# A change to a kernel

A Trainium2 kernel in raw Bass. Each change is traced through the code before it is run; then its result is given, and at the end why.

## The inputs

From the reference program:

~~~python
kernel_name = 'mk_xattn_ffn_d2_seqx_r4_8f4743'
~~~

The reference program's inputs, by name, type and shape:

~~~text
x: float32 [4, 1024, 256]
ctx_1024: float32 [4, 77, 256]
mask_BxSxS2_ik0: int32 [4, 1024, 77]
L0_xattn_Wq: float32 [256, 256]
L0_xattn_bq: float32 [256]
L0_xattn_Wk: float32 [256, 256]
L0_xattn_bk: float32 [256]
L0_xattn_Wv: float32 [256, 256]
L0_xattn_bv: float32 [256]
L0_xattn_Wo: float32 [256, 256]
L0_xattn_bo: float32 [256]
L0_ffn_W1: float32 [256, 1024]
L0_ffn_b1: float32 [1024]
L0_ffn_quantum_phases: float32 [1024]
L0_ffn_quantum_weights_real: float32 [1024]
L0_ffn_quantum_weights_imag: float32 [1024]
L0_ffn_W2: float32 [1024, 256]
L0_ffn_b2: float32 [256]
L1_xattn_W_kv: float32 [256, 512]
L1_xattn_b_kv: float32 [512]
L1_xattn_W_q: float32 [256, 256]
L1_xattn_b_q: float32 [256]
L1_xattn_W_o: float32 [256, 256]
L1_xattn_b_o: float32 [256]
L1_ffn_w_gate: float32 [704, 256]
L1_ffn_w_up: float32 [704, 256]
L1_ffn_w_down: float32 [256, 704]
~~~

## The kernel

This version passes the check below. Parts that the changes do not touch are left out, as marked.

~~~python
from contextlib import ExitStack
import concourse.bass as bass
from concourse import mybir
P = 128
ALU = mybir.AluOpType
ACT = mybir.ActivationFunctionType
AX = mybir.AxisListType
# ... lines 8 to 13 stand in the diff
KC = D // P
R = S // P
T = B * R
HK = H * KV
NCH = -(-HK // P)
HKP = NCH * P
CH = [c * P // KV for c in range(NCH)]
NJ = 3
VW = HD + 1
QB = 16
NF1 = -(-FF1 // P)
# ... lines 25 to 30 left out
GU_COLS = 2 * NF1 * D
W4_COLS = GU_COLS + KC * NF1 * P
W4_PIECES = 8
PIECE = W4_COLS // W4_PIECES
PB = PIECE // QB
C_BQ, C_BK, C_BV, C_B1, C_TH, C_WR, C_WI, C_END = 0, 4, 8, 12, 20, 28, 36, 44
def valid(t, n=T):
    return not isinstance(t, int) or 0 <= t < n
def wait(eng, sem, count):
    if not isinstance(count, int) or count > 0:
        eng.wait_ge(sem, count)
# ... lines 42 to 52 left out
def build(nc, x_in, ctx_in, mask_in, att0_in, att1_in, w1_in, w2_in, w4_in, cols_in, rows_in,
          blockmask_in, headmask_in, ident_in, out):
    with ExitStack() as ctx:
        def sb(name, shape, dt=F32):
            return ctx.enter_context(nc.sbuf_tensor(name, shape, dt))
        def sem(name):
            return ctx.enter_context(nc.semaphore(name))
        x = sb("x", [P, T, D])
        ident = sb("ident", [P, P])
        identb = sb("identb", [P, P], BF16)
        keyident = sb("keyident", [KV, 6 * KV], BF16)
        cols = sb("cols", [P, C_END])
        rows = sb("rows", [P, 3, D])
        blockmask = sb("blockmask", [P, NCH * NJ])
        headmask = sb("headmask", [P, 8])
        ctxc = sb("ctxc", [P, KC, B, 3 * KV])
        kT = sb("kT", [P, KC, B * KV])
        wat = [sb(f"wat{l}", [P, KC, 4 * D + HD]) for l in range(2)]
        kblk = sb("kblk", [P, B, KC, 8 * KV])
        vblk = sb("vblk", [P, B, NCH * NJ * VW])
# ... lines 73 to 86 stand in the diff
        in_x0, in_x, in_w1, in_mask, in_ffn, in_w4 = (
            sem(n) for n in ("in_x0", "in_x", "in_w1", "in_mask", "in_ffn", "in_w4"))
        w4_max, w4_scale, w4_inv, w4_scaled, w4_val, w4_exp, w4_pow, w4_sum, w4_round, w4_done = (
# ... lines 90 to 106 stand in the diff
            for k in range(KC):
                mm = nc.tensor.matmul(self.psK[h][:, 0:B * KV], wat[:, k, D + h * P:D + (h + 1) * P],
                                      ctxc[:, k, :, 0:KV], start=(k == 0), stop=(k == KC - 1))
            mm.then_inc(self.k_mm, 1)
        for k in range(KC):
            mm = nc.tensor.matmul(self.psB[:, 0:D],
                                  cols[:, C_BV + 2 * l + k:C_BV + 2 * l + k + 1].broadcast_to([P, P]),
                                  wat[:, k, 2 * D:3 * D], start=(k == 0), stop=(k == KC - 1))
        mm.then_inc(self.bias_mm, 1)
        for b in range(B):
            if b >= 2:
                pe.wait_ge(self.vblk_done, b - 1)
            for c in range(NCH):
                off, v0 = (c * P) % KV, 3 * D + CH[c] * HD
                for k in range(KC):
                    mm = nc.tensor.matmul(self.psV[b % 2][:, c * NJ * HD:(c + 1) * NJ * HD],
                                          ctxc[:, k, b, off:off + P], wat[:, k, v0:v0 + NJ * HD],
                                          start=(k == 0), stop=(k == KC - 1))
            mm.then_inc(self.v_mm, 1)
    def on_scalar(self, act):
        for h in range(KC):
            act.wait_ge(self.k_mm, h + 1)
            self.nc.scalar.activation(self.g["kT"][:, h, :], self.psK[h][:, 0:B * KV], ACT.Identity,
                                      bias=self.g["cols"][:, C_BK + 2 * self.l + h:C_BK + 2 * self.l + h + 1]
# ... lines 131 to 133 left out
        ve.tensor_tensor(self.g["kblk"][:, b, h, :].rearrange("p (n k) -> p n k", n=8),
                         self.g["kT"][:, h, b * KV:(b + 1) * KV].unsqueeze(1).broadcast_to([P, 8, KV]),
                         self.g["headmask"][:, :].unsqueeze(2).broadcast_to([P, 8, KV]),
                         ALU.mult).then_inc(self.kblk_done, 1)
# ... lines 138 to 140 left out
    def on_vector(self, dve):
# ... lines 142 to 149 left out
        for b in range(B):
# ... lines 151 to 154 left out
            nc.vector.tensor_tensor(vb[:, :, 0:HD],
                                    self.psV[b % 2][:, 0:NCH * NJ * HD].rearrange("p (n w) -> p n w", w=HD),
                                    g["blockmask"][:, :].unsqueeze(2).broadcast_to([P, NCH * NJ, HD]),
                                    ALU.mult).then_inc(self.vblk_done, 1)
def first_blocks(nc, sem, g):
    x, ident, identb, keyident, cols, wat = (g[n] for n in ("x", "ident", "identb", "keyident", "cols", "wat"))
    expo, coef, thb = g["expo"], g["coef"], g["thb"]
    with ExitStack() as ctx:
        def ps(name, shape, dt=F32):
            return ctx.enter_context(nc.psum_tensor(name, shape, dt))
        ang = ctx.enter_context(nc.sbuf_tensor("ang", [P, 4, 16], F32))
        blocks = ContextBlocks(nc, sem, g, 0, [ps(f"psK{h}", [P, 512]) for h in range(KC)],
                               [ps(f"psV{n}", [P, 512]) for n in range(2)], ps("psB", [P, 512]))
        in_const, in_ctx, in_w0, ang_link, ang_ready, sin_ready = (
            sem(n) for n in ("in_const", "in_ctx", "in_w0", "ang_link", "ang_ready", "sin_ready"))
        with nc.Block() as block:
            @block.sync
            def _(sp):
                ctx_in = g["ctx_in"].rearrange("(k p) (b n) -> k p b n", p=P, b=B)
                for rep in range(3):
                    for k in range(KC):
                        sp.dma_start(g["ctxc"][:, k, :, rep * KV:(rep + 1) * KV], ctx_in[k]).then_inc(in_ctx, 16)
                sp.dma_start(wat[0][:], g["att0_in"].rearrange("(k p) n -> p k n", p=P)).then_inc(in_w0, 16)
                xv = g["x_in"].rearrange("b (p r) d -> b p r d", r=R)
                sp.dma_start(x[:, 0:R, :], xv[0]).then_inc(g["in_x0"], 16)
# ... lines 180 to 187 stand in the diff
                                 g["mask_in"][b].rearrange("(p r) k -> p (r k)", r=R)).then_inc(g["in_mask"], 16)
                sp.dma_start(wat[1][:], g["att1_in"].rearrange("(k p) n -> p k n", p=P)).then_inc(g["in_w1"], 16)
            @block.tensor
            def _(pe):
                pe.wait_ge(in_ctx, 16 * 6)
                pe.wait_ge(in_const, 16 * 5)
                pe.wait_ge(in_w0, 16)
                blocks.on_tensor(pe)
            @block.scalar
            def _(act):
                for dst, src in ((cols, "cols_in"), (g["headmask"], "headmask_in"), (g["rows"], "rows_in"),
                                 (g["blockmask"], "blockmask_in"), (ident, "ident_in")):
                    act.dma_start(dst[:], g[src]).then_inc(in_const, 16)
# ... lines 201 to 205 left out
            def _(pool):
                nc.gpsimd.memset(expo[:, 0:1], -0.5)
                nc.gpsimd.memset(expo[:, 1:2], 1e-5)
                pool.wait_ge(in_const, 16 * 5)
                nc.gpsimd.tensor_copy(identb[:], ident[:])
# ... lines 211 to 214 left out
            def _(dve):
# ... lines 216 to 235 left out
                link(nc.vector.tensor_tensor(cs, ang[:, 3, 8:16], cols[:, C_WR:C_WR + 8], ALU.mult))
                link(nc.vector.tensor_tensor(sn, ang[:, 3, 0:8], cols[:, C_WI:C_WI + 8], ALU.mult))
                link(nc.vector.tensor_tensor(sn, sn, cs, ALU.add))
                link(nc.vector.scalar_tensor_tensor(coef[:], sn, 0.1, cols[:, C_WI:C_WI + 8], ALU.mult, ALU.mult))
                blocks.on_vector(dve)
def w4_scales(nc, dve, g, n):
    piece = g["w4"][:, n * PIECE:(n + 1) * PIECE].rearrange("p (b q) -> p b q", q=QB)
    sc, inv, neg = (g["w4scale"][:, j, n, :] for j in range(3))
    nc.vector.tensor_reduce(sc, piece, AX.X, ALU.max, apply_absolute_value=True).then_inc(g["w4_max"], 1)
    dve.wait_ge(g["w4_max"], n + 1)
    nc.vector.tensor_scalar(sc, sc, 1.0 / 6.0, 1e-12, ALU.mult, ALU.max).then_inc(g["w4_scale"], 1)
    dve.wait_ge(g["w4_scale"], n + 1)
    nc.vector.reciprocal(inv, sc).then_inc(g["w4_inv"], 1)
    nc.vector.tensor_scalar(neg, sc, -1.0, None, ALU.mult)
    dve.wait_ge(g["w4_inv"], n + 1)
    nc.vector.tensor_scalar(inv, inv, 1.0 - 2.0 ** -22, None, ALU.mult).then_inc(g["w4_scaled"], 1)
def w4_scale_up(nc, pool, g, n):
    piece = g["w4"][:, n * PIECE:(n + 1) * PIECE].rearrange("p (b q) -> p b q", q=QB)
    pool.wait_ge(g["w4_scaled"], n + 1)
# ... lines 255 to 270 stand in the diff
    nc.gpsimd.tensor_tensor(piece, w, piece, ALU.subtract).then_inc(g["w4_round"], 1)
    pool.wait_ge(g["w4_round"], n + 1)
    piece = piece.rearrange("p (b q) -> p b q", q=QB)
# ... lines 274 to 287 stand in the diff
        for m in range(2):
            for k in range(KC):
# ... lines 290 to 299 stand in the diff
                pe.wait_ge(g["in_w1"], 16)
                blocks.on_tensor(pe)
                for b in range(B):
                    if b >= 2:
                        pe.wait_ge(mb_done, b - 1)
                    for r in range(R):
                        t = b * R + r
                        mm = nc.tensor.transpose(psM[b % 2][:, r * P:(r + 1) * P], mb[:, t * KV:(t + 1) * KV],
                                                 identb[:])
                    mm.then_inc(mb_mm, 1)
                pe.wait_ge(blocks.kT_ready, KC)
                pe.wait_ge(blocks.bias_done, 1)
# ... lines 312 to 317 stand in the diff
            @block.scalar
            def _(act):
                blocks.on_scalar(act)
                for b in range(B):
                    act.wait_ge(mb_mm, b + 1)
# ... lines 323 to 335 stand in the diff
    wat, kblk, vblk = g["wat"][l], g["kblk"], g["vblk"]
    scale = float(HD) ** -0.5
    ROW = 2 * l
    with ExitStack() as ctx:
        def sb(name, shape, dt=F32):
            return ctx.enter_context(nc.sbuf_tensor(f"a{l}_{name}", shape, dt))
        def ps(name, shape, dt=F32):
            return ctx.enter_context(nc.psum_tensor(f"a{l}_{name}", shape, dt))
        def sm(name):
            return sem(f"a{l}_{name}")
        st = sb("st", [P, 2, 6])
        mv = sb("mv", [P, 2, 2])
        rstd = sb("rstd", [P, 2, 1])
        xhat = sb("xhat", [P, 2, D])
        xTs = sb("xTs", [P, 2, KC * P])
# ... lines 351 to 355 left out
        on = sb("on", [P, 2, D])
# ... lines 357 to 361 left out
        psY = ps("psY", [P, 512])
        pad_set, st_set, mv_ready, ve_set, rstd_ready, xhat_ready, bias_added = (sm(n) for n in (
            "pad_set", "st_set", "mv_ready", "ve_set", "rstd_ready", "xhat_ready", "bias_added"))
        xT_mm, xT_copied, q_mm, q_copied, score_mm, mx_set, shifted_ready, prob_mm, prob_ready = (sm(n) for n in (
            "xT_mm", "xT_copied", "q_mm", "q_copied", "score_mm", "mx_set", "shifted_ready", "prob_mm", "prob_ready"))
        pv_mm, rden_set, on_ready, oT_mm, oT_copied, y_mm, x_done = (sm(n) for n in (
            "pv_mm", "rden_set", "on_ready", "oT_mm", "oT_copied", "y_mm", "x_done"))
        FIRST, LAST, LOOP_FROM, LOOP_TO = -3, T + 2, 5, T - 3
# ... lines 370 to 558 left out
def ffn_sine(nc, sem, g):
    x, ident, cols, rows, expo = (g[n] for n in ("x", "ident", "cols", "rows", "expo"))
    w1, w2, coef, thb = g["w1"], g["w2"], g["coef"], g["thb"]
    G = 4
    NG = T // G
    NF = FF0 // P
    N = G * P
    AHEAD = 3
    with ExitStack() as ctx:
        def sb(name, shape, dt=F32):
            return ctx.enter_context(nc.sbuf_tensor(f"s_{name}", shape, dt))
        def ps(name, shape, dt=F32):
            return ctx.enter_context(nc.psum_tensor(f"s_{name}", shape, dt))
        def sm(name):
            return sem(f"s_{name}")
        st = sb("st", [P, G, 6])
        mv = sb("mv", [P, G, 2])
        rstd = sb("rstd", [P, G, 1])
        xhat = sb("xhat", [P, G, D])
        xTs = sb("xTs", [P, 2, KC, N])
# ... lines 579 to 582 left out
        hid = sb("hid", [P, 4, N])
        psH = [ps(f"psH{n}", [P, N]) for n in range(4)]
        psY = [ps(f"psY{n}", [P, 2, D]) for n in range(2)]
        psX = [ps(f"psX{n}", [P, G, P]) for n in range(KC)]
        st_set, mv_ready, ve_set, rstd_ready, xhat_ready, bias_added, xT_mm, xT_copied = (sm(n) for n in (
            "st_set", "mv_ready", "ve_set", "rstd_ready", "xhat_ready", "bias_added", "xT_mm", "xT_copied"))
        h_mm, arg_ready, turn_set, turns_set, red_set, red_ready, sine_ready, pre_ready, hid_ready = (
            sm(n) for n in ("h_mm", "arg_ready", "turn_set", "turns_set", "red_set", "red_ready", "sine_ready",
                            "pre_ready", "hid_ready"))
        hid_used, x_done = sm("hid_used"), sm("x_done")
        FIRST, LAST, LOOP_FROM, LOOP_TO = -1, NG + 1, 1, NG - 1
        def at(s, f):
            return s + f // NF, f % NF
        with nc.Block() as block:
            @block.vector
            def _(dve):
                def residual(s):
                    wait(dve, hid_used, NF * (s + 1))
                    wait(dve, bias_added, G * (s + 1))
                    for b in range(2):
                        xs = x[:, bass.ds(s * G + 2 * b, 2), :]
                        nc.vector.tensor_tensor(xs, xs, psY[b][:], ALU.add).then_inc(x_done, 1)
                def normalise(s, q):
                    t = s * G + q
                    wait(dve, rstd_ready, t + 1)
                    wait(dve, xT_mm, s)
                    nc.vector.tensor_scalar(xhat[:, q, :], x[:, t, :], mv[:, q, 0:1], rstd[:, q, :],
                                            ALU.subtract, ALU.mult).then_inc(xhat_ready, 1)
                def step(s, u):
# ... lines 612 to 623 stand in the diff
                            wait(dve, sine_ready, n + 1)
                            wait(dve, hid_ready, n - 1)
                            nc.vector.scalar_tensor_tensor(pre[:, f1 % 2, :], sine[:, f1 % 2, :],
                                                           coef[:, f1:f1 + 1], psH[f1 % 4][:], ALU.mult, ALU.add
                                                           ).then_inc(pre_ready, 1)
                        if f < 2 and valid(s + 1, NG):
                            for q in (2 * f, 2 * f + 1):
                                nc.vector.bn_stats(st[:, q, :], x[:, (s + 1) * G + q, :]).then_inc(st_set, 1)
                            wait(dve, st_set, (s + 1) * G + 2 * f + 2)
                        s2, f2 = at(s, f + AHEAD)
                        if valid(s2, NG):
# ... lines 635 to 637 left out
                            nc.vector.tensor_scalar(k, a, 1.0 / TWO_PI, MAGIC, ALU.mult, ALU.add
                                                    ).then_inc(turn_set, 1)
                            wait(dve, turn_set, n + 1)
                            nc.vector.tensor_scalar(k, k, MAGIC, -TWO_PI, ALU.subtract, ALU.mult
                                                    ).then_inc(turns_set, 1)
                            wait(dve, turns_set, n + 1)
                            nc.vector.tensor_tensor(a, a, k, ALU.add).then_inc(red_set, 1)
                            wait(dve, red_set, n + 1)
                            nc.vector.tensor_scalar(a, a, PI_IN, -PI_IN, ALU.min, ALU.max).then_inc(red_ready, 1)
                        if valid(s + 1, NG):
                            if f < 2:
                                for q in (2 * f, 2 * f + 1):
                                    nc.vector.bn_aggr(mv[:, q, :], st[:, q, :]).then_inc(mv_ready, 1)
# ... lines 651 to 653 left out
                run_steps(dve, step, FIRST, LAST, LOOP_FROM, LOOP_TO)
            @block.gpsimd
            def _(pool):
                def step(s, u):
                    if valid(s + 1, NG):
                        for q in range(G):
                            t = (s + 1) * G + q
                            wait(pool, mv_ready, t + 1)
                            nc.gpsimd.tensor_tensor(rstd[:, q, :], mv[:, q, 1:2], expo[:, 1:2], ALU.add).then_inc(ve_set, 1)
                            wait(pool, ve_set, t + 1)
                            nc.gpsimd.tensor_tensor(rstd[:, q, :], rstd[:, q, :], expo[:, 0:1], ALU.pow
                                                    ).then_inc(rstd_ready, 1)
                        for q in range(G):
                            t = (s + 1) * G + q
# ... lines 668 to 681 stand in the diff
                def step(s, u):
                    for f in range(NF):
                        if valid(s, NG):
                            n = NF * s + f
                            wait(act, pre_ready, n + 1)
                            wait(act, hid_used, n - 3)
                            nc.scalar.activation(hid[:, f % 4, :], pre[:, f % 2, :], ACT.Relu,
                                                 bias=cols[:, C_B1 + f:C_B1 + f + 1]).then_inc(hid_ready, 1)
                        s1, f1 = at(s, f + 1)
                        if valid(s1, NG):
# ... lines 692 to 696 left out
                        if f == 4 and valid(s + 1, NG):
                            wait(act, xT_mm, s + 2)
                            for k in range(KC):
                                last = nc.scalar.copy(xTs[:, 1 - u, k, :], psX[k][:].rearrange("p q n -> p (q n)"))
                            last.then_inc(xT_copied, 1)
                        s2, f2 = at(s, f + AHEAD)
                        if valid(s2, NG):
# ... lines 704 to 710 left out
            def _(pe):
                pe.wait_ge(g["in_ffn"], 32)
                def step(s, u):
                    for f in range(NF):
                        s2, f2 = at(s, f + AHEAD)
                        if valid(s2, NG):
                            n = NF * s2 + f2
                            if f2 == 0:
                                wait(pe, xT_copied, s2 + 1)
                            wait(pe, pre_ready, n - 3)
                            for k in range(KC):
                                mm = nc.tensor.matmul(psH[f2 % 4][:], w1[:, k, f2 * P:(f2 + 1) * P],
                                                      xTs[:, u if f + AHEAD < NF else 1 - u, k, :],
                                                      start=(k == 0), stop=(k == KC - 1))
                            mm.then_inc(h_mm, 1)
                        if valid(s, NG):
                            wait(pe, hid_ready, NF * s + f + 1)
                            for q in range(G):
                                if f == 0 and q % 2 == 0:
                                    wait(pe, x_done, 2 * (s - 1) + q // 2 + 1)
                                mm = nc.tensor.matmul(psY[q // 2][:, q % 2, :], hid[:, f % 4, q * P:(q + 1) * P],
                                                      w2[:, f, :], start=(f == 0 and q % 2 == 0),
                                                      stop=(f == NF - 1), skip_group_check=True)
                            mm.then_inc(hid_used, 1)
                        if f == 3 and valid(s + 1, NG):
                            wait(pe, xhat_ready, G * (s + 2))
                            for k in range(KC):
                                for q in range(G):
                                    mm = nc.tensor.transpose(psX[k][:, q, :], xhat[:, q, k * P:(k + 1) * P], ident[:])
# ... lines 740 to 746 stand in the diff
    with ExitStack() as ctx:
        def sb(name, shape, dt=F32):
            return ctx.enter_context(nc.sbuf_tensor(f"f_{name}", shape, dt))
        def ps(name, shape, dt=F32):
            return ctx.enter_context(nc.psum_tensor(f"f_{name}", shape, dt))
        def sm(name):
            return sem(f"f_{name}")
# ... lines 754 to 784 stand in the diff
            return ap.unsqueeze(2).broadcast_to([P, n, QB])
# ... lines 786 to 841 stand in the diff
                        wait(dve, quant["h"]["val_ready"], i - 1)
                        nc.vector.tensor_tensor(hid[:, u, :].rearrange("p (m n) -> p m n", m=2),
# ... lines 844 to 850 stand in the diff
            @block.gpsimd
            def _(pool):
                def scale_up(k, src, t, u):
                    q = quant[k]
                    wait(pool, q["scaled_ready"], t + 1)
                    nc.gpsimd.tensor_tensor(blocks(q["val"][:, u, :]), blocks(src), spread(q["inv"][:, u, :], q["n"]),
                                            ALU.mult).then_inc(q["val_ready"], 1)
                def scale_down(k, t, u, used, count):
                    q = quant[k]
                    wait(pool, q["round_ready"], t + 1)
                    wait(pool, used, count)
                    nc.gpsimd.tensor_tensor(blocks(q["res"][:, u, 0:q["n"] * QB]), blocks(q["val"][:, u, :]),
# ... lines 863 to 883 stand in the diff
                def step(i, u):
                    v = 1 - u
                    if valid(i):
                        wait(act, gu_mm, 2 * i + 1)
                        wait(act, hid_ready, i - 1)
                        nc.scalar.activation(silu[:, u, :].rearrange("p (m n) -> p m n", m=2), psG[:, :, 0:HALF],
                                             ACT.Silu).then_inc(silu_ready, 1)
                    if valid(i + 1):
# ... lines 892 to 898 stand in the diff
                            wait(act, hT_mm, 2 * t + n + 1)
                            if n == 0:
                                wait(act, y_mm, t - 1)
                            nc.scalar.copy(hTs[:, u, c0 * P:c1 * P], psT[n][:, 0:(c1 - c0) * P]
                                           ).then_inc(hT_copied, 1)
                run_steps(act, step, FIRST, LAST, LOOP_FROM, LOOP_TO)
            @block.tensor
            def _(pe):
# ... lines 907 to 929 stand in the diff
                        mm.then_inc(xT_mm, 1)
                    if valid(i - 2):
                        t = i - 2
                        wait(pe, pad_set, 2)
                        wait(pe, quant["h"]["res_ready"], t + 1)
                        for n, (c0, c1) in enumerate(HT):
                            wait(pe, hT_copied, 2 * (t - 1) + n + 1)
                            for c in range(c0, c1):
                                mm = nc.tensor.transpose(psT[n][:, (c - c0) * P:(c - c0 + 1) * P],
                                                         quant["h"]["res"][:, u, c * P:(c + 1) * P], ident[:])
                            mm.then_inc(hT_mm, 1)
                        wait(pe, x_done, t)
                        for n, (c0, c1) in enumerate(HT):
                            wait(pe, hT_copied, 2 * t + n + 1)
                            for c in range(c0, c1):
                                mm = nc.tensor.matmul(psY[:, 0:D], hTs[:, u, c * P:(c + 1) * P], wdT[:, c, :],
                                                      start=(c == 0), stop=(c == NF1 - 1))
                        mm.then_inc(y_mm, 1)
                run_steps(pe, step, FIRST, LAST, LOOP_FROM, LOOP_TO)
            @block.sync
            def _(sp):
                for t in range(0, T, OUT_TILES):
# ... lines 952 to 1009 left out
~~~

## The check

Each version is built for the chip and then run in the instruction-level simulator with its race detector on. The run must end, and the outputs must be finite and agree with the reference within bounds. A version can fail by a data race, a semaphore race, a deadlock, NaN or inf, wrong values, a read of memory that it has not written, or a refusal by the build. The simulator fills memory that was never written with NaN and refuses most reads of bytes that still belong to an earlier tile.

## Change 1, to the kernel above

~~~diff
--- before.py
+++ after.py
@@ -8,6 +8,7 @@
 F32 = mybir.dt.float32
 BF16 = mybir.dt.bfloat16
 I32 = mybir.dt.int32
+F32R = mybir.dt.float32r
 B, S, D, KV = 4, 1024, 256, 77
 H, HD = 16, 16
 FF0, FF1 = 1024, 704
@@ -73,14 +74,8 @@
         mask = sb("mask", [P, T * KV], I32)
         mb = sb("mb", [P, T * KV], BF16)
         mbT = sb("mbT", [KV, T * P], BF16)
-        wff = sb("wff", [P, KC * 2 * FF1 + NF1 * D])
-        w1 = wff[:, 0:KC * FF0].rearrange("p (k n) -> p k n", k=KC)
-        w2 = wff[:, KC * FF0:KC * FF0 + FF0 // P * D].rearrange("p (k n) -> p k n", k=FF0 // P)
-        wguT = wff[:, 0:KC * 2 * FF1].rearrange("p (k n) -> p k n", k=KC)
-        wdT = wff[:, KC * 2 * FF1:].rearrange("p (c n) -> p c n", c=NF1)
         w4 = sb("w4", [P, W4_COLS])
         w4scale = sb("w4scale", [P, 3, W4_PIECES, PB])
-        w4pow = sb("w4pow", [P, 2, PIECE])
         expo = sb("expo", [P, 2])
         coef = sb("coef", [P, 8])
         thb = sb("thb", [P, 8])
@@ -90,17 +85,23 @@
             sem(n) for n in ("w4_max", "w4_scale", "w4_inv", "w4_scaled", "w4_val", "w4_exp", "w4_pow", "w4_sum",
                              "w4_round", "w4_done"))
         g = locals()
-        first_blocks(nc, sem, g)
-        attention(nc, sem, 0, g)
-        ffn_sine(nc, sem, g)
+        with ExitStack() as early:
+            g["w1"] = early.enter_context(nc.sbuf_tensor("w1", [P, KC, FF0], F32))
+            g["w2"] = early.enter_context(nc.sbuf_tensor("w2", [P, FF0 // P, D], F32))
+            g["w4pow"] = early.enter_context(nc.sbuf_tensor("w4pow", [P, 4, PIECE], F32))
+            first_blocks(nc, sem, g)
+            attention(nc, sem, 0, g)
+            ffn_sine(nc, sem, g)
+        g["wgu"] = ctx.enter_context(nc.sbuf_tensor("wgu", [P, 2, KC, 2 * FF1], F32R))
+        g["wdT"] = ctx.enter_context(nc.sbuf_tensor("wdT", [P, NF1, D], F32))
         second_blocks(nc, sem, g)
         attention(nc, sem, 1, g)
         ffn_fp4(nc, sem, g)
 class ContextBlocks:
     def __init__(self, nc, sem, g, l, psK, psV, psB):
         self.nc, self.g, self.l, self.psK, self.psV, self.psB = nc, g, l, psK, psV, psB
-        for n in ("k_mm", "kT_ready", "kblk_done", "v_mm", "vblk_done", "bias_mm", "bias_done"):
-            self.__dict__[n] = sem(f"b{l}_{n}")
+        self.k_mm, self.kT_ready, self.kblk_done, self.v_mm, self.vblk_done, self.bias_mm, self.bias_done = (
+            sem(f"b{l}_{n}") for n in ("k_mm", "kT_ready", "kblk_done", "v_mm", "vblk_done", "bias_mm", "bias_done"))
     def on_tensor(self, pe):
         nc, l, ctxc, wat, cols = self.nc, self.l, self.g["ctxc"], self.g["wat"][self.l], self.g["cols"]
         for h in range(KC):
@@ -180,8 +181,8 @@
                 for b in range(1, B):
                     sp.dma_start(x[:, b * R:(b + 1) * R, :], xv[b]).then_inc(g["in_x"], 16)
                 w1v, w2v = (g[n].rearrange("(k p) n -> p k n", p=P) for n in ("w1_in", "w2_in"))
-                sp.dma_start(g["w1"], w1v).then_inc(g["in_ffn"], 16)
-                sp.dma_start(g["w2"], w2v).then_inc(g["in_ffn"], 16)
+                sp.dma_start(g["w1"][:], w1v).then_inc(g["in_ffn"], 16)
+                sp.dma_start(g["w2"][:], w2v).then_inc(g["in_ffn"], 16)
                 sp.dma_start(g["w4"][:], g["w4_in"]).then_inc(g["in_w4"], 16)
                 for b in range(B):
                     sp.dma_start(g["mask"][:, b * R * KV:(b + 1) * R * KV],
@@ -255,16 +256,16 @@
     nc.gpsimd.tensor_tensor(piece, piece, g["w4scale"][:, 1, n, :].unsqueeze(2).broadcast_to([P, PB, QB]),
                             ALU.mult).then_inc(g["w4_val"], 1)
 def w4_powers(nc, dve, g, n):
-    piece, w = g["w4"][:, n * PIECE:(n + 1) * PIECE], g["w4pow"][:, n % 2, :]
+    piece, w = g["w4"][:, n * PIECE:(n + 1) * PIECE], g["w4pow"][:, n % 4, :]
     dve.wait_ge(g["w4_val"], n + 1)
-    if n >= 2:
-        dve.wait_ge(g["w4_round"], n - 1)
+    if n >= 4:
+        dve.wait_ge(g["w4_round"], n - 3)
     nc.vector.tensor_scalar(w.bitcast(I32), piece.bitcast(I32), 0x7F800000, 0x00400000, ALU.bitwise_and,
                             ALU.bitwise_or).then_inc(g["w4_exp"], 1)
     dve.wait_ge(g["w4_exp"], n + 1)
     nc.vector.tensor_scalar(w, w, 1.5, 2.0 ** 22, ALU.max, ALU.mult).then_inc(g["w4_pow"], 1)
 def w4_rounding(nc, pool, g, n):
-    piece, w = g["w4"][:, n * PIECE:(n + 1) * PIECE], g["w4pow"][:, n % 2, :]
+    piece, w = g["w4"][:, n * PIECE:(n + 1) * PIECE], g["w4pow"][:, n % 4, :]
     pool.wait_ge(g["w4_pow"], n + 1)
     nc.gpsimd.tensor_tensor(piece, w, piece, ALU.add).then_inc(g["w4_sum"], 1)
     pool.wait_ge(g["w4_sum"], n + 1)
@@ -274,14 +275,14 @@
     nc.gpsimd.tensor_tensor(piece, piece, g["w4scale"][:, 2, n, :].unsqueeze(2).broadcast_to([P, PB, QB]),
                             ALU.mult).then_inc(g["w4_done"], 1)
 def second_blocks(nc, sem, g):
-    ident, identb, mb, mbT, w4, wguT, wdT = (g[n] for n in ("ident", "identb", "mb", "mbT", "w4", "wguT", "wdT"))
+    ident, identb, mb, mbT, w4, wgu, wdT = (g[n] for n in ("ident", "identb", "mb", "mbT", "w4", "wgu", "wdT"))
     with ExitStack() as ctx:
         def ps(name, shape, dt=F32):
             return ctx.enter_context(nc.psum_tensor("m_" + name, shape, dt))
         psX = [ps(f"psX{n}", [P, 512]) for n in range(4)]
         psM = [ps(f"psM{n}", [KV, 8 * P], BF16) for n in range(2)]
         blocks = ContextBlocks(nc, sem, g, 1, psX[0:2], [ps(f"psV{n}", [P, 512]) for n in range(2)], psX[2])
-        mb_mm, mb_done, w_mm, w_copied = sem("mb_mm"), sem("mb_done"), sem("w_mm"), sem("w_copied")
+        mb_mm, mb_done, w_mm, w_copied, w_low = (sem(n) for n in ("mb_mm", "mb_done", "w_mm", "w_copied", "w_low"))
         gu = w4[:, 0:GU_COLS].rearrange("p (m j k) -> p m j k", m=2, j=NF1)
         dn = w4[:, GU_COLS:].rearrange("p (j n) -> p j n", j=KC)
         groups = []
@@ -290,10 +291,11 @@
                 for j0 in (0, 3):
                     n = min(3 * P, FF1 - j0 * P)
                     groups.append(([gu[:, m, j, k * P:(k + 1) * P] for j in range(j0, j0 + 3)],
-                                   wguT[:, k, m * FF1 + j0 * P:m * FF1 + j0 * P + n], n))
+                                   [wgu[:, part, k, m * FF1 + j0 * P:m * FF1 + j0 * P + n] for part in range(2)],
+                                   n))
         for c in range(0, NF1, 2):
             groups.append(([dn[:, j, q * P:(q + 1) * P] for q in (c, c + 1) for j in range(KC)],
-                           wdT[:, c:c + 2, :].rearrange("p c n -> p (c n)"), 4 * P))
+                           [wdT[:, c:c + 2, :].rearrange("p c n -> p (c n)")], 4 * P))
         with nc.Block() as block:
             @block.tensor
             def _(pe):
@@ -312,6 +314,7 @@
                 for n, (srcs, _, _) in enumerate(groups):
                     if n >= 4:
                         pe.wait_ge(w_copied, n - 3)
+                        pe.wait_ge(w_low, n - 3)
                     for q, src in enumerate(srcs):
                         mm = nc.tensor.transpose(psX[n % 4][:, q * P:(q + 1) * P], src, ident[:])
                     mm.then_inc(w_mm, 1)
@@ -323,13 +326,18 @@
                     nc.scalar.copy(mbT[:, b * R * P:(b + 1) * R * P], psM[b % 2][:]).then_inc(mb_done, 1)
                 for n, (_, dst, cnt) in enumerate(groups):
                     act.wait_ge(w_mm, n + 1)
-                    nc.scalar.copy(dst, psX[n % 4][:, 0:cnt]).then_inc(w_copied, 1)
+                    nc.scalar.copy(dst[0], psX[n % 4][:, 0:cnt]).then_inc(w_copied, 1)
             @block.gpsimd
             def _(pool):
                 blocks.on_gpsimd(pool)
             @block.vector
             def _(dve):
                 blocks.on_vector(dve)
+                for n, (_, dst, cnt) in enumerate(groups):
+                    if len(dst) == 2:
+                        dve.wait_ge(w_copied, n + 1)
+                        nc.vector.tensor_tensor(dst[1], psX[n % 4][:, 0:cnt], dst[0].bitcast(F32), ALU.subtract
+                                                ).then_inc(w_low, 1)
 def attention(nc, sem, l, g):
     x, ident, keyident, mbT, cols, rows, expo = (
         g[n] for n in ("x", "ident", "keyident", "mbT", "cols", "rows", "expo"))
@@ -612,12 +620,14 @@
                     for f in range(NF):
                         if f == 0 and valid(s - 1, NG):
                             residual(s - 1)
+                        if isinstance(s, int) and s == -1 and f >= 4:
+                            if f == 4:
+                                dve.wait_ge(g["in_w4"], 16)
+                            w4_scales(nc, dve, g, 2 * (f - 4))
+                            w4_scales(nc, dve, g, 2 * (f - 4) + 1)
                         if isinstance(s, int) and s == 0:
-                            if f == 0:
-                                dve.wait_ge(g["in_w4"], 16)
-                            w4_scales(nc, dve, g, f)
-                        if isinstance(s, int) and s == NG - 1:
-                            w4_powers(nc, dve, g, f)
+                            for n in {3: (0, 1), 4: (2, 3), 5: (4,), 6: (5, 6), 7: (7,)}.get(f, ()):
+                                w4_powers(nc, dve, g, n)
                         s1, f1 = at(s, f + 1)
                         if valid(s1, NG):
                             n = NF * s1 + f1
@@ -668,14 +678,15 @@
                             wait(pool, xhat_ready, t + 1)
                             nc.gpsimd.tensor_tensor(x[:, t, :], x[:, t, :], rows[:, 1, :], ALU.add
                                                     ).then_inc(bias_added, 1)
+                    if isinstance(s, int) and s == -1:
+                        for n in range(W4_PIECES):
+                            w4_scale_up(nc, pool, g, n)
                     if isinstance(s, int) and s == 0:
                         for n in range(W4_PIECES):
-                            w4_scale_up(nc, pool, g, n)
+                            w4_rounding(nc, pool, g, n)
+                    if isinstance(s, int) and s == NG - 1:
                         pool.wait_ge(g["in_mask"], 16 * B)
                         nc.gpsimd.tensor_scalar(g["mb"][:], g["mask"][:], 0.0, MASKED, ALU.is_equal, ALU.mult)
-                    if isinstance(s, int) and s == NG - 1:
-                        for n in range(W4_PIECES):
-                            w4_rounding(nc, pool, g, n)
                 run_steps(pool, step, FIRST, LAST, LOOP_FROM, LOOP_TO)
             @block.scalar
             def _(act):
@@ -740,7 +751,7 @@
                             mm.then_inc(xT_mm, 1)
                 run_steps(pe, step, FIRST, LAST, LOOP_FROM, LOOP_TO)
 def ffn_fp4(nc, sem, g):
-    x, ident, expo, wguT, wdT, out = (g[n] for n in ("x", "ident", "expo", "wguT", "wdT", "out"))
+    x, ident, expo, wgu, wdT, out = (g[n] for n in ("x", "ident", "expo", "wgu", "wdT", "out"))
     NX, NH = D // QB, FF1 // QB
     HALF = FF1 // 2
     OUT_TILES = 4
@@ -754,31 +765,38 @@
         st = sb("st", [P, 2, 6])
         mv = sb("mv", [P, 2, 2])
         rstd = sb("rstd", [P, 2, 1])
+        shift = sb("shift", [P, 2, 1])
         xhat = sb("xhat", [P, 2, D])
-        xTs = sb("xTs", [P, 2, KC * P])
+        xTs = sb("xTs", [P, 2, 2, KC * P], F32R)
         silu = sb("silu", [P, 2, FF1])
         hid = sb("hid", [P, 2, FF1])
         hTs = sb("hTs", [P, 2, NF1 * P])
-        quant = {}
+        quant, taken = {}, 0
+        old = g["kblk"][:].rearrange("p b k n -> p (b k n)")
         for kind, n, pad in (("x", NX, D), ("h", NH, NF1 * P)):
-            quant[kind] = dict(n=n, val=sb(kind + "val", [P, 2, n * QB]), pow=sb(kind + "pow", [P, 2, n * QB]),
-                               res=sb(kind + "res", [P, 2, pad]), am=sb(kind + "am", [P, 2, n]),
-                               inv=sb(kind + "inv", [P, 2, n]), neg=sb(kind + "neg", [P, 2, n]),
+            quant[kind] = dict(n=n, am=sb(kind + "am", [P, 2, n]), inv=sb(kind + "inv", [P, 2, n]),
+                               neg=sb(kind + "neg", [P, 2, n]),
                                **{e: sm(f"{kind}_{e}") for e in (
                                    "am_set", "scale_set", "inv_set", "scaled_ready", "val_ready", "exp_set",
-                                   "pow_set", "sum_set", "round_ready", "res_ready")})
+                                   "pow_ready", "sum_set", "round_ready", "res_ready")})
+            for part, width in (("val", n * QB), ("pow", n * QB), ("res", pad)):
+                if kind == "x":
+                    quant[kind][part] = sb(kind + part, [P, 2, width])
+                else:
+                    quant[kind][part] = old[:, taken:taken + 2 * width].rearrange("p (u n) -> p u n", u=2)
+                    taken += 2 * width
         psG = ps("psG", [P, 2, 512])
         psU = ps("psU", [P, 2, 512])
         psT = [ps(f"psT{n}", [P, 512]) for n in range(2)]
         psX = ps("psX", [P, 512])
         psY = ps("psY", [P, 512])
         HT = [(0, 3), (3, 6)]
-        pad_set, st_set, mv_ready, ve_set, rstd_ready, xhat_ready = (sm(n) for n in (
-            "pad_set", "st_set", "mv_ready", "ve_set", "rstd_ready", "xhat_ready"))
-        xT_mm, xT_copied, gu_mm, silu_ready, hid_ready, hT_mm, hT_copied, y_mm, x_done, stored = (sm(n) for n in (
-            "xT_mm", "xT_copied", "gu_mm", "silu_ready", "hid_ready", "hT_mm", "hT_copied", "y_mm", "x_done",
-            "stored"))
-        FIRST, LAST, LOOP_FROM, LOOP_TO = -4, T + 2, 5, T - 5
+        pad_set, st_set, mv_ready, ve_set, rstd_ready, shift_ready, xhat_ready = (sm(n) for n in (
+            "pad_set", "st_set", "mv_ready", "ve_set", "rstd_ready", "shift_ready", "xhat_ready"))
+        xT_mm, xT_high, xT_low, gu_mm, silu_ready, hid_ready, hT_mm, hT_copied, y_mm, x_done, stored = (
+            sm(n) for n in ("xT_mm", "xT_high", "xT_low", "gu_mm", "silu_ready", "hid_ready", "hT_mm",
+                            "hT_copied", "y_mm", "x_done", "stored"))
+        FIRST, LAST, LOOP_FROM, LOOP_TO = -5, T + 2, 5, T - 5
         def blocks(ap):
             return ap.rearrange("p (b q) -> p b q", q=QB)
         def spread(ap, n):
@@ -786,56 +804,45 @@
         with nc.Block() as block:
             @block.vector
             def _(dve):
-                def scales(k, src, t, u):
+                def largest(k, src, t, u):
                     q = quant[k]
+                    wait(dve, q["res_ready"], t - 1)
                     nc.vector.tensor_reduce(q["am"][:, u, :], blocks(src), AX.X, ALU.max,
                                             apply_absolute_value=True).then_inc(q["am_set"], 1)
+                def scale(k, t, u):
+                    q = quant[k]
                     wait(dve, q["am_set"], t + 1)
                     nc.vector.tensor_scalar(q["am"][:, u, :], q["am"][:, u, :], 1.0 / 6.0, 1e-12, ALU.mult, ALU.max
                                             ).then_inc(q["scale_set"], 1)
+                def inverse(k, t, u):
+                    q = quant[k]
                     wait(dve, q["scale_set"], t + 1)
-                    wait(dve, q["res_ready"], t - 1)
                     nc.vector.reciprocal(q["inv"][:, u, :], q["am"][:, u, :]).then_inc(q["inv_set"], 1)
                     nc.vector.tensor_scalar(q["neg"][:, u, :], q["am"][:, u, :], -1.0, None, ALU.mult)
+                def lowered(k, t, u):
+                    q = quant[k]
                     wait(dve, q["inv_set"], t + 1)
                     nc.vector.tensor_scalar(q["inv"][:, u, :], q["inv"][:, u, :], 1.0 - 2.0 ** -22, None, ALU.mult
                                             ).then_inc(q["scaled_ready"], 1)
-                def rounding(k, t, u):
+                def exponents(k, t, u):
                     q = quant[k]
+                    wait(dve, q["val_ready"], t + 1)
+                    nc.vector.tensor_scalar(q["pow"][:, u, :].bitcast(I32), q["val"][:, u, :].bitcast(I32), 0x7F800000,
+                                            0x00400000, ALU.bitwise_and, ALU.bitwise_or).then_inc(q["exp_set"], 1)
+                def powers(k, t, u):
+                    q = quant[k]
+                    wait(dve, q["exp_set"], t + 1)
+                    nc.vector.tensor_scalar(q["pow"][:, u, :], q["pow"][:, u, :], 1.5, 2.0 ** 22, ALU.max, ALU.mult
+                                            ).then_inc(q["pow_ready"], 1)
+                def rounding(t, u):
+                    q = quant["h"]
                     v, w = q["val"][:, u, :], q["pow"][:, u, :]
-                    wait(dve, q["val_ready"], t + 1)
-                    nc.vector.tensor_scalar(w.bitcast(I32), v.bitcast(I32), 0x7F800000, 0x00400000,
-                                            ALU.bitwise_and, ALU.bitwise_or).then_inc(q["exp_set"], 1)
-                    wait(dve, q["exp_set"], t + 1)
-                    nc.vector.tensor_scalar(w, w, 1.5, 2.0 ** 22, ALU.max, ALU.mult).then_inc(q["pow_set"], 1)
-                    wait(dve, q["pow_set"], t + 1)
+                    wait(dve, q["pow_ready"], t + 1)
                     nc.vector.tensor_tensor(v, w, v, ALU.add).then_inc(q["sum_set"], 1)
                     wait(dve, q["sum_set"], t + 1)
                     nc.vector.tensor_tensor(v, w, v, ALU.subtract).then_inc(q["round_ready"], 1)
                 def step(i, u):
                     v = 1 - u
-                    if valid(i - 1):
-                        rounding("h", i - 1, v)
-                    if valid(i + 2):
-                        rounding("x", i + 2, u)
-                    if valid(i + 4):
-                        nc.vector.bn_stats(st[:, u, :], x[:, i + 4, :]).then_inc(st_set, 1)
-                        wait(dve, st_set, i + 5)
-                    if valid(i + 3):
-                        t = i + 3
-                        wait(dve, rstd_ready, t + 1)
-                        wait(dve, quant["x"]["val_ready"], t - 1)
-                        nc.vector.tensor_scalar(xhat[:, v, :], x[:, t, :], mv[:, v, 0:1], rstd[:, v, :],
-                                                ALU.subtract, ALU.mult).then_inc(xhat_ready, 1)
-                    if valid(i + 4):
-                        nc.vector.bn_aggr(mv[:, u, :], st[:, u, :]).then_inc(mv_ready, 1)
-                    if valid(i + 3):
-                        wait(dve, xhat_ready, i + 4)
-                        scales("x", xhat[:, v, :], i + 3, v)
-                    if valid(i - 2):
-                        t = i - 2
-                        wait(dve, y_mm, t + 1)
-                        nc.vector.tensor_tensor(x[:, t, :], x[:, t, :], psY[:, 0:D], ALU.add).then_inc(x_done, 1)
                     if valid(i):
                         wait(dve, silu_ready, i + 1)
                         wait(dve, gu_mm, 2 * i + 2)
@@ -844,7 +851,45 @@
                                                 silu[:, u, :].rearrange("p (m n) -> p m n", m=2),
                                                 psU[:, :, 0:HALF], ALU.mult).then_inc(hid_ready, 1)
                         wait(dve, hid_ready, i + 1)
-                        scales("h", hid[:, u, :], i, u)
+                        largest("h", hid[:, u, :], i, u)
+                    if valid(i - 2):
+                        wait(dve, y_mm, i - 1)
+                        nc.vector.tensor_tensor(x[:, i - 2, :], x[:, i - 2, :], psY[:, 0:D], ALU.add
+                                                ).then_inc(x_done, 1)
+                    if valid(i):
+                        scale("h", i, u)
+                    if valid(i + 5):
+                        nc.vector.bn_stats(st[:, v, :], x[:, i + 5, :]).then_inc(st_set, 1)
+                    if valid(i):
+                        inverse("h", i, u)
+                        lowered("h", i, u)
+                    if valid(i + 2):
+                        exponents("x", i + 2, u)
+                    if valid(i + 1):
+                        wait(dve, xT_high, i + 2)
+                        nc.vector.tensor_tensor(xTs[:, v, 1, :], psX[:, 0:KC * P], xTs[:, v, 0, :].bitcast(F32),
+                                                ALU.subtract).then_inc(xT_low, 1)
+                    if valid(i + 4):
+                        wait(dve, rstd_ready, i + 5)
+                        wait(dve, xhat_ready, i + 3)
+                        nc.vector.tensor_scalar(shift[:, u, :], mv[:, u, 0:1], rstd[:, u, :], -1.0, ALU.mult,
+                                                ALU.mult).then_inc(shift_ready, 1)
+                    if valid(i + 5):
+                        wait(dve, st_set, i + 6)
+                    if valid(i + 2):
+                        powers("x", i + 2, u)
+                    if valid(i + 5):
+                        nc.vector.bn_aggr(mv[:, v, :], st[:, v, :]).then_inc(mv_ready, 1)
+                    if valid(i + 3):
+                        wait(dve, xhat_ready, i + 4)
+                        largest("x", xhat[:, v, :], i + 3, v)
+                        scale("x", i + 3, v)
+                        inverse("x", i + 3, v)
+                        lowered("x", i + 3, v)
+                    if valid(i):
+                        exponents("h", i, u)
+                        powers("h", i, u)
+                        rounding(i, u)
                 for u in range(2):
                     nc.vector.memset(quant["h"]["res"][:, u, FF1:], 0.0).then_inc(pad_set, 1)
                 run_steps(dve, step, FIRST, LAST, LOOP_FROM, LOOP_TO)
@@ -863,21 +908,27 @@
                                             spread(q["neg"][:, u, :], q["n"]), ALU.mult).then_inc(q["res_ready"], 1)
                 def step(i, u):
                     v = 1 - u
-                    if valid(i - 1):
-                        scale_down("h", i - 1, v, hT_mm, 2 * (i - 2))
+                    if valid(i):
+                        scale_up("h", hid[:, u, :], i, u)
                     if valid(i + 2):
+                        q = quant["x"]
+                        a, w = q["val"][:, u, :], q["pow"][:, u, :]
+                        wait(pool, q["pow_ready"], i + 3)
+                        nc.gpsimd.tensor_tensor(a, w, a, ALU.add).then_inc(q["sum_set"], 1)
+                        wait(pool, q["sum_set"], i + 3)
+                        nc.gpsimd.tensor_tensor(a, w, a, ALU.subtract).then_inc(q["round_ready"], 1)
                         scale_down("x", i + 2, u, xT_mm, i + 1)
-                    if valid(i + 4):
-                        t = i + 4
-                        wait(pool, mv_ready, t + 1)
-                        nc.gpsimd.tensor_tensor(rstd[:, u, :], mv[:, u, 1:2], expo[:, 1:2], ALU.add).then_inc(ve_set, 1)
-                        wait(pool, ve_set, t + 1)
-                        nc.gpsimd.tensor_tensor(rstd[:, u, :], rstd[:, u, :], expo[:, 0:1], ALU.pow
+                    if valid(i + 5):
+                        wait(pool, mv_ready, i + 6)
+                        nc.gpsimd.tensor_tensor(rstd[:, v, :], mv[:, v, 1:2], expo[:, 1:2], ALU.add
+                                                ).then_inc(ve_set, 1)
+                        wait(pool, ve_set, i + 6)
+                        nc.gpsimd.tensor_tensor(rstd[:, v, :], rstd[:, v, :], expo[:, 0:1], ALU.pow
                                                 ).then_inc(rstd_ready, 1)
                     if valid(i + 3):
                         scale_up("x", xhat[:, v, :], i + 3, v)
                     if valid(i):
-                        scale_up("h", hid[:, u, :], i, u)
+                        scale_down("h", i, u, hT_mm, 2 * (i - 1))
                 run_steps(pool, step, FIRST, LAST, LOOP_FROM, LOOP_TO)
             @block.scalar
             def _(act):
@@ -892,7 +943,13 @@
                         t = i + 1
                         wait(act, xT_mm, t + 1)
                         wait(act, gu_mm, 2 * (t - 1))
-                        nc.scalar.copy(xTs[:, v, :], psX[:, 0:KC * P]).then_inc(xT_copied, 1)
+                        nc.scalar.copy(xTs[:, v, 0, :], psX[:, 0:KC * P]).then_inc(xT_high, 1)
+                    if valid(i + 4):
+                        t = i + 4
+                        wait(act, shift_ready, t + 1)
+                        wait(act, quant["x"]["val_ready"], t - 1)
+                        nc.scalar.activation(xhat[:, u, :], x[:, t, :], ACT.Identity, bias=shift[:, u, :],
+                                             scale=rstd[:, u, :]).then_inc(xhat_ready, 1)
                     if valid(i - 2):
                         t = i - 2
                         for n, (c0, c1) in enumerate(HT):
@@ -907,23 +964,24 @@
                 def step(i, u):
                     v = 1 - u
                     if valid(i):
-                        wait(pe, xT_copied, i + 1)
+                        wait(pe, xT_low, i + 1)
                         for m, dst in enumerate((psG, psU)):
                             if m == 0:
                                 wait(pe, silu_ready, i)
                             else:
                                 wait(pe, hid_ready, i)
                             for h in range(2):
-                                for k in range(KC):
-                                    n0 = m * FF1 + h * HALF
-                                    mm = nc.tensor.matmul(dst[:, h, 0:HALF], xTs[:, u, k * P:(k + 1) * P],
-                                                          wguT[:, k, n0:n0 + HALF], start=(k == 0),
-                                                          stop=(k == KC - 1))
+                                n0 = m * FF1 + h * HALF
+                                terms = [(k, a, b) for k in range(KC) for a, b in ((1, 0), (0, 1), (0, 0))]
+                                for n, (k, a, b) in enumerate(terms):
+                                    mm = nc.tensor.matmul(dst[:, h, 0:HALF], xTs[:, u, a, k * P:(k + 1) * P],
+                                                          wgu[:, b, k, n0:n0 + HALF], start=(n == 0),
+                                                          stop=(n == len(terms) - 1))
                             mm.then_inc(gu_mm, 1)
                     if valid(i + 1):
                         t = i + 1
                         wait(pe, quant["x"]["res_ready"], t + 1)
-                        wait(pe, xT_copied, t)
+                        wait(pe, xT_low, t)
                         for k in range(KC):
                             mm = nc.tensor.transpose(psX[:, k * P:(k + 1) * P],
                                                      quant["x"]["res"][:, v, k * P:(k + 1) * P], ident[:])
~~~

### Trace

**Step 1. The diff in order.**
- Header: `F32R` is added.
- `build`: `wff` goes. `w1`, `w2` and `w4pow` (now 4 slots) live in `early`, and `wgu` (F32R, high and low parts) and `wdT` follow them.
- `ContextBlocks`: the same seven semaphores, assigned differently.
- `first_blocks`: DMA destinations become `g["w1"][:]` and `g["w2"][:]`.
- `w4_powers`/`w4_rounding`: slot `n % 4`, wait `n - 3`.
- `second_blocks`: a DVE low part, semaphore `w_low`.
- `ffn_sine`: scales and scale-up move to s = -1, powers and rounding to s = 0, the mask to s = NG-1.
- `ffn_fp4`: `shift`, a split `xTs`, h buffers over `kblk`, xhat on ACT, x rounding on Pool, DVE reordered, FIRST = -5, three-term matmuls.

**Step 2. Space and overlays.** NF1 = 6, W4_COLS = 3072 + 1536 = 4608, PIECE = 576. The `early` set is 8192 + 8192 + 9216 = 25600 B per partition. Then `wgu` 22528 + `wdT` 6144 = 28672 B. The persistent buffers printed come to about 137 KB, and those of `ffn_fp4` to about 31 KB, so near 197 KB against the about 208 KiB that the Trainium skill (SBUF) leaves usable. The attention total cannot be formed, as its lines are left out. The h overlay takes 1408 + 1408 + 1536 = 4352 columns of `kblk`'s 4 * 2 * 616 = 4928, so it fits. `kblk` has no printed reader in `ffn_fp4`.

**Step 3. Are all bytes of `wgu` written?** For each m and k, j0 = 0 writes 384 columns and j0 = 3 writes 320, which is 704, in both parts. The subtraction reads PSUM once and SBUF once, which VectorE may do. Both matmul operands are F32R, the moving width is 352 and each output stays in one bank. The printed lines show no refusal; the builder's float32r rules are not visible.

**Step 4. Can `w_low` starve PE?** There are 8 two-part groups and 3 one-part groups. PE at n = 10 waits `w_low` >= 7, and DVE reaches 8. At n = 4 it waits 1, so the low part of group 0 has read bank 0. DVE waits `w_copied` n + 1 before reading `dst[0]`. This closes.

**Step 5. The w4 work.** DVE at s = -1, f = 4..7 does scales 0..7 and waits on nothing from Pool there. Pool scales up at the end of its step -1. At s = 0 DVE issues powers 0,1 at f = 3 and 2,3 at f = 4, and at f = 5 power 4 waits `w4_round` >= 1. Would Pool still be held by `xhat_ready` of group 1? The normalise calls are left out. But in the same f = 5 trip DVE takes an argument from `h_mm` of group 1, whose matmuls need `xT_copied` and so xhat; only normalise calls by f = 4 fit the loop that ran before. Pool rounding 0..3 then needs powers already issued. Powers 5, 6 and 7 need rounds 2, 3 and 4. The slot wait n - 3 names piece n - 4, the right one.

**Step 6. Parity in `ffn_fp4`.** Assuming u is the parity of i, as the old code used it, tiles i-2, i, i+2, i+4 use u and i+1, i+3, i+5 use v. Each new access agrees. i + 5 is 0 at FIRST = -5 and 31 at the last loop trip i = 26.

**Step 7. x rounding on Pool.** Pool waits `pow_ready` i+3, adds, waits `sum_set`, subtracts, and `scale_down` waits `round_ready`. The `pow` slot for tile i+2 is rewritten by `exponents` in DVE step i; the slot's last reader was tile i. `largest("x")` for tile i+2 waited `res_ready` >= i+1 in step i-1, which closes the reuse. The cross-core warning in the Trainium skill (GPSIMD) does not apply, since each core works on its own partitions.

**Step 8. The split xTs.** ACT writes the high part after `gu_mm` >= 2(t-1) = 2i, so matmuls of tile i-1 are done. DVE waits `xT_high` i+2 before the low part. PE waits `xT_low` >= t before rewriting `psX`. Ordered.

**Step 9. rstd, whose reader moved to ACT.** Who protects `rstd` from Pool's rewrite? In DVE step -3, shift(1) waits `xhat_ready` >= 0, which is skipped, then `bn_aggr` of tile 2 raises `mv_ready` to 3. Only after that does `largest("x")` of tile 0 wait `xhat_ready` 1. Pool step -3 waits `mv_ready` 3 and writes `rstd[:, 0, :]`. ACT's xhat(0) of step -4 reads that slot, and no wait puts the read before the write. Step -2 has the same gap for tile 1. From step -1, `xT_high` orders it, and later `silu_ready` does too. In practice ACT has a few DVE and Pool instructions of slack, but this is an unordered pair.

**Step 10. ACT's new wait in steady state.** ACT step i issues silu(i), the high copy of i+1, xhat(i+4), then the hTs copies of i-2. The xhat line waits `wait(act, shift_ready, t + 1)`, i.e. i+5. Where does DVE produce it? In step i, after `largest("h")`, the residual, `scale`, `bn_stats`, `exponents` and the low part. The residual comes first and waits `wait(dve, y_mm, i - 1)`.

Run i = 2:
- DVE has done steps up to 1, so `shift_ready` is 6, from shift(5). In step 2 it computes hid(2), reaches the residual of tile 0 and waits `y_mm` >= 1.
- PE step 2 transposes tile 0's h `res` into `psT`, then waits `hT_copied` >= 1 before the matmuls that raise `y_mm` to 1.
- ACT raises `hT_copied` in `if valid(i - 2)` of step 2, behind xhat(6) in its queue. xhat(6) waits `shift_ready` >= 7.
- DVE raises `shift_ready` to 7 only after that residual.

Could an earlier PE step raise `y_mm` to 1? Its only increment for tile 0 is under `valid(i - 2)` at i = 2. Could ACT pass the blocked wait? Its stream is in order. The cycle DVE to PE to ACT to DVE is closed.

**Step 11. Does i = 2 get reached?** At i = 0 and 1 the residual and the hTs copy are absent, since i-2 is negative. ACT's xhat(4) and xhat(5) get their shifts once DVE passes the low part, which needs PE's x transpose and ACT's high copy, both before xhat. The h path at i = 0: Pool scales up first, DVE then rounds, Pool scales down. These steps progress, so the stop falls at i = 2.

**Step 12. Weighing.** Two faults stand. The `rstd` gap in steps -3 and -2 is a missing order whose harm depends on timing, though a strict detector could name it earlier. The cycle at i = 2 stops every schedule, and no speed of any engine avoids it. The forecast is a deadlock in `ffn_fp4`, with a data race report on `rstd` as the alternative.

Verdict before the run: it deadlocks (chance of passing: 2 in 100).

### Result

The version failed with a data race.

~~~text
RaceCondition: Single-core race (core 0)
WRITE(f_rstd) without proper synchronization with prior op READ(f_rstd) which is Activation instruction #682, but this WRITE is only synchronized with Activation instructions through #681.
Prior Instruction I-5963 : ACT Activation wait:S[f_shift_ready]>=1 out=[dt.float32@f_xhat_set:[[512, 128], [1, 256]]] in=[dt.float32@x_set:[[8192, 128], [1, 256]], dt.float32@f_shift_set:[[2, 128], [1, 1]], dt.float32@f_rstd_set:[[2, 128], [1, 1]], 0] func=ActivationFunctionType.Identity  update:S[f_xhat_ready]++1
Current Instruction I-5726 :  PL TensorTensor wait:S[f_mv_ready]>=3 out=[dt.float32@f_rstd_set:[[2, 128], [1, 1]]] in=[dt.float32@f_mv_set+1:[[4, 128], [1, 1]], dt.float32@expo_set+1:[[2, 128], [1, 1]]] op=AluOpType.add  update:S[f_ve_set]++1
~~~

## Trying a fix

Step 9 found the reported race: Pool's I-5726, waiting `f_mv_ready` >= 3, rewrites `f_rstd` for tile 2 with no order after ACT's I-5963, which waits `f_shift_ready` >= 1. Step 10 found the second fault behind it, the cycle through `y_mm` and `hT_copied`; both are mended.

~~~diff
--- before.py
+++ after.py
@@ -921,4 +921,5 @@
                     if valid(i + 5):
                         wait(pool, mv_ready, i + 6)
+                        wait(pool, xhat_ready, i + 4)
                         nc.gpsimd.tensor_tensor(rstd[:, v, :], mv[:, v, 1:2], expo[:, 1:2], ALU.add
                                                 ).then_inc(ve_set, 1)
@@ -945,10 +946,4 @@
                         wait(act, gu_mm, 2 * (t - 1))
                         nc.scalar.copy(xTs[:, v, 0, :], psX[:, 0:KC * P]).then_inc(xT_high, 1)
-                    if valid(i + 4):
-                        t = i + 4
-                        wait(act, shift_ready, t + 1)
-                        wait(act, quant["x"]["val_ready"], t - 1)
-                        nc.scalar.activation(xhat[:, u, :], x[:, t, :], ACT.Identity, bias=shift[:, u, :],
-                                             scale=rstd[:, u, :]).then_inc(xhat_ready, 1)
                     if valid(i - 2):
                         t = i - 2
@@ -959,4 +954,10 @@
                             nc.scalar.copy(hTs[:, u, c0 * P:c1 * P], psT[n][:, 0:(c1 - c0) * P]
                                            ).then_inc(hT_copied, 1)
+                    if valid(i + 4):
+                        t = i + 4
+                        wait(act, shift_ready, t + 1)
+                        wait(act, quant["x"]["val_ready"], t - 1)
+                        nc.scalar.activation(xhat[:, u, :], x[:, t, :], ACT.Identity, bias=shift[:, u, :],
+                                             scale=rstd[:, u, :]).then_inc(xhat_ready, 1)
                 run_steps(act, step, FIRST, LAST, LOOP_FROM, LOOP_TO)
             @block.tensor
~~~

Pool now waits for the xhat of tile i+3 before it writes `rstd` for tile i+5; that xhat belongs to ACT step i-1, so no cycle arises. ACT copies `hTs` before it waits for `shift_ready`, so PE can raise `y_mm` and DVE can pass the residual. No buffer grows. The risks are a later fault that the early stop hid, such as a numerical bound in the split matmuls, and the left-out `run_steps`. A pass is likely. Chance of passing: 85 in 100.

The patched version passed the check.

The run confirms that with both edits the check finds no race, no deadlock and no wrong value; the patched version was not run on a chip. The Pool wait names tile i+3, the last reader of that `rstd` slot, so it adds no more order than needed. The ACT move was not tested alone. In ACT's stream xhat(i+4) now queues behind the `hTs` copies and their waits on `hT_mm` and `y_mm`.

## Why change 1 failed

The deciding rule is that engines order each other only through semaphores, as the Trainium skill (The Big Picture) states. In the earlier kernel the reader of `rstd` was on DVE, and each step's `wait(dve, xhat_ready, i + 4)` preceded the next step's `bn_aggr`, so `mv_ready` carried that order.

A chip could scale tile 0 by a half-updated or wrong `rstd`, depending on timing. The wait cycle in the failing version would hang a chip by the printed code. Neither was run there.

The trace in hindsight. Step 12 went wrong in its ranking. Step 9 had found the exact pair, tile and step, yet step 12 called it "a missing order whose harm depends on timing" and ranked the i = 2 cycle first. That weighed whether values would be damaged. The check asks whether an order exists, and none did on any schedule, so the report was certain as well. It also falls in step -3, while DVE's `wait(dve, y_mm, i - 1)` first blocks at i = 2. The remark about slack in step 9 led the same way.

Step 10's cycle holds on recount, though the failing run ended too early to show it. The patched version lacks it, since ACT copies `hTs` before it waits for `shift_ready`.

To carry over. When a read moves to another engine, check that the signal which lets the buffer's writer reuse the slot still implies that read, prologue steps included. Under a race detector, rank a missing order by where it occurs, not by the likelihood of damage.
